# A change to a kernel

A Trainium2 kernel in raw Bass. Each change is traced through the code before it is run; then its result is given, and at the end why.

## The inputs

From the reference program:

~~~python
kernel_name = 'mk_prb_d2_jaxref_r8_62faa0'
~~~

The reference program's inputs, by name, type and shape:

~~~text
L0_attn_encoding: float32 [4, 1024, 128]
L0_attn_R: float32 [128, 128]
L0_ffn_gate_w: float32 [16, 128]
L0_ffn_w_gate: float32 [16, 128, 64]
L0_ffn_w_up: float32 [16, 128, 64]
L0_ffn_w_down: float32 [16, 64, 128]
L0_ffn_ws_gate: float32 [128, 64]
L0_ffn_ws_up: float32 [128, 64]
L0_ffn_ws_down: float32 [64, 128]
L1_attn_w_q: float32 [128, 128]
L1_attn_s_q: float32 []
L1_attn_b_q: float32 [128]
L1_attn_w_k: float32 [128, 128]
L1_attn_s_k: float32 []
L1_attn_b_k: float32 [128]
L1_attn_w_v: float32 [128, 128]
L1_attn_s_v: float32 []
L1_attn_b_v: float32 [128]
L1_attn_w_o: float32 [128, 128]
L1_attn_s_o: float32 []
L1_attn_b_o: float32 [128]
L1_ffn_g1: float32 [128]
L1_ffn_g2: float32 [128]
L1_ffn_w_down: float32 [128, 64]
L1_ffn_wq: float32 [64, 64]
L1_ffn_wk: float32 [64, 64]
L1_ffn_wv: float32 [64, 64]
L1_ffn_w_up: float32 [64, 128]
L1_ffn_router_w: float32 [128, 8]
L1_ffn_w1: float32 [8, 128, 256]
L1_ffn_w2: float32 [8, 256, 128]
L1_ffn_w3: float32 [8, 128, 256]
~~~

## The kernel

This version passes the check below. Parts that the changes do not touch are left out, as marked.

~~~python
from contextlib import ExitStack
import numpy as np
import concourse.bass as bass
from concourse import mybir
F32 = mybir.dt.float32
BF16 = mybir.dt.bfloat16
ALU = mybir.AluOpType
ACT = mybir.ActivationFunctionType
AX_X = mybir.AxisListType.X
P = 128
B, S, D = 4, 1024, 128
T = S // P
HALF = 512
HEADS = 16
PARTS = 3
HD = 8
HF = HD + 1
HDC = 4
HFC = HDC + 1
ROWS = PARTS * PARTS * HF
ROWSC = PARTS * PARTS * HFC
GH = 4
GROUPS = HEADS // GH
GR = GH * PARTS * HF
GRC = GH * PARTS * HFC
CW = P // GH
OC = GH * HF
MR = GH * PARTS
E0, M0 = 16, 64
E1, M1 = 8, 256
L = 64
C0 = (E0 + 1) * M0 // P + 1
C1 = E1 * M1 // P
CHUNKS = C0 + C1
STEPS = 2 * CHUNKS
EPS = 1e-5
ROUTE_SCALE = 2.5
ROUTE_EPS = 1e-20
NEG = -1e30
THETA = 10000.0
def constants():
# ... lines 42 to 68 left out
    rev0 = np.tile(E0 - np.arange(E0), (P, 1))
    rev1 = np.tile(E1 - np.arange(E1), (P, 1))
# ... lines 71 to 73 left out
    def __init__(self, eng, sem, base):
        self.eng, self.sem, self.base, self.n = eng, sem, base, 0
    def done(self, ins):
        ins.then_inc(self.sem, 1)
        self.n += 1
    def wait(self):
        self.eng.wait_ge(self.sem, self.base + self.n)
def build(nc, h):
    with ExitStack() as ctx:
        def sb(name, cols, dt=F32):
            return ctx.enter_context(nc.sbuf_tensor(name, [P, cols], dt))
        def sem(name):
            return ctx.enter_context(nc.semaphore(name))
# ... lines 87 to 91 left out
        for _ in range(4):
            picks.append(const_b[:, at:at + GH * P])
            at += GH * P
        pick_q, pick_k, pick_qc, pick_kc = picks
# ... lines 96 to 143 left out
        nmax0 = sb("nmax0", T)
        sum0 = sb("sum0", T)
        rsum = sb("rsum", T)
        routes = sb("routes", T * PARTS * CW, BF16)
        slot = lambda n: buf[:, n * S:(n + 1) * S]
        p0 = [slot(0), slot(1)]
        pT0 = slot(2)
        encR = slot(3)
        sg = [slot(4)[:, 0:HALF], slot(4)[:, HALF:]]
        gu = [slot(5)[:, 0:HALF], slot(5)[:, HALF:]]
        hid = [slot(6)[:, 0:HALF], slot(6)[:, HALF:]]
        yT = slot(7)
        routeT = slot(3)[:, 0:HALF].bitcast(BF16)
        rest = slot(0)
        small = slot(1)[:, 0:6 * T * E0]
        spin_a, spin_b = slot(1), slot(2)
        cT, qk_c, turned = slot(3), slot(4), slot(5)
        q_turn = slot(6)[0:GR, 0:HALF].bitcast(BF16)
        k_turn = slot(6)[0:GR, HALF:].bitcast(BF16)
        q_tok, k_tok, v_tok = (qkv[:, n * S:(n + 1) * S] for n in range(3))
        heads_out, heads_outT = q_tok, k_tok
        heads_c = v_tok[:, 0:T * L]
        heads_cT = v_tok[0:L, :]
        mT = k_tok[:, 0:HALF].bitcast(BF16)
        v_c = k_tok[:, HALF:]
        q_parts_c, k_parts_c = x_b[:].bitcast(BF16), xnT[:].bitcast(BF16)
        PC = T * GROUPS * GRC
        qpc = q_parts_c[:, 0:PC].rearrange("p (n a d) -> p n a d", a=PARTS, d=HFC)
        kpc = k_parts_c[:, 0:PC].rearrange("p (n a d) -> p n a d", a=PARTS, d=HFC)
        q_turn_c, k_turn_c = q_parts[0:GR, 0:S], q_parts[0:GR, S:2 * S]
        qp = q_parts[:].rearrange("p (n a d) -> p n a d", a=PARTS, d=HF)
        kp = k_parts[:].rearrange("p (n a d) -> p n a d", a=PARTS, d=HF)
        v_st = v_ones[:].rearrange("p (k j c) -> p k j c", j=GH, c=CW)
        mp = m_parts[:].rearrange("p (t j a) -> p t j a", a=PARTS, j=GH)
        rt = routes[:].rearrange("p (t a e) -> p t a e", a=PARTS, e=CW)
        ps = [ctx.enter_context(nc.psum_tensor(f"ps{n}", [P, S], F32)) for n in range(4)]
        names = """weights_in x_in out_stored setup_done var_ready std_ready tok_ready tokT_psum tokT_ready
        encr_psum encr_ready s0_psum max0_ready p0_ready pt_psum pt_ready o0_psum o0_used
        logit_psum shift1_ready e_ready route_ready rt_psum rt_ready gu_psum sg_ready gu_ready hid_ready down_done
        y_ready ytok_psum x1_ready qkv_psum qkv_used ct_psum ct_ready qkv_c_psum parts_ready parts_c_ready
        stack_psum stack_ready qc_psum qc_ready kc_psum kc_ready
        s_psum max_done m_steps m_split mt_psum mt_ready m_rows st_psum st_psum_causal p_ready p_ready_causal pv_done o_evac ot_psum
        norm_done v_staged proj_psum dve_steps rsum_done""".split()
        s = {n: sem(n) for n in names}
        block = ctx.enter_context(nc.Block())
        N_WEIGHTS = 21
        LOADED = 16 * N_WEIGHTS
        CREDIT = 2
        DVE_STEPS = 166
        M_STEPS = 5
        QKV_C_BANKS = (2, 3, 6, 7)
        PIECES = [[(j, t, half, lo, min(lo + HALF, (t + 1) * P if causal else S))
                   for j in range(GH) for t in range(T) for half, lo in enumerate(range(0, (t + 1) * P if causal else S, HALF))]
                  for causal in (False, True)]
        UNITS = [[(kc, j, max(kc * P, half * HALF) if causal else half * HALF, (half + 1) * HALF)
                  for kc in range(T) for j in range(GH) for half in range(2) if not (causal and kc * P >= (half + 1) * HALF)]
                 for causal in (False, True)]
        NP, NU = [len(p) for p in PIECES], [len(u) for u in UNITS]
        UNIT_BANKS, PIECE_BANKS = (0, 1, 2), (6, 7)
        LAST_BANKS = UNIT_BANKS + PIECE_BANKS
        SIDE_BANK = 3
        EARLY = 6
        def bank(n):
            return ps[n // 2][:, n % 2 * HALF:(n % 2 + 1) * HALF]
        def banks_of_units(kind, last):
            return LAST_BANKS if kind == 1 and last else UNIT_BANKS
        def piece_bank(kind, i):
            if kind == 1 or i < EARLY:
                return bank(PIECE_BANKS[i % 2]), 2
            return bank(((SIDE_BANK,) + PIECE_BANKS)[i % 3]), 3
        def side_bank(g, side):
            return bank(PIECE_BANKS[0] if (g, side) == (0, "k") else SIDE_BANK)
        TURNS = 2 * GH + 1
        def plan(kind, g):
            todo = [[] for _ in range(NU[kind])]
            def spread(items, lo, hi):
                for k, item in enumerate(items):
                    todo[lo + k * (hi - lo) // len(items)].append(item)
            if (kind, g) != (0, 0):
                spread([("values", 0), ("values", 1)], 1, 3)
                spread([("outputs", 0), ("outputs", 1)], 6, 8)
            stacks = {(0, 3): ((0, 8, 22), (1, 22, 61)), (1, 0): ((2, 8, 44),), (1, 1): ((3, 8, 44),)}
            for group, lo, hi in stacks.get((kind, g), ()):
                spread([("stack", group, m, side) for m in range(TURNS) for side in "qk"], lo, hi)
            if kind == 0:
                lo, hi, after = (2, 58, 0) if g < GROUPS - 1 else (23, 57, 1)
            else:
                lo, hi, after = 2, 41, 1
            if (kind, g) != (1, GROUPS - 1):
                spread([("piece", i) for i in range(NP[after])], lo, hi)
                todo[hi + 1].append(("maxima", 0))
            return todo
        ST_PSUM, P_READY = ("st_psum", "st_psum_causal"), ("p_ready", "p_ready_causal")
        def pieces_before(b, kind, g):
            return b * GROUPS * sum(NP) + kind * GROUPS * NP[0] + g * NP[kind]
        @block.sync
        def _(sp):
            loads = [(const_b[:], h["const_b"]), (const_f[:], h["const_f"]), (R_w[:], h["R"]), (gate0[:], h["gate0"]),
                     (wg0[:], h["wg0"]), (wu0[:], h["wu0"]), (wd0[:, 0:(C0 - 1) * D], h["wd0a"]), (wd0[0:M0, (C0 - 1) * D:], h["wd0b"]),
                     (wqkv[:], h["wqkv"]), (wo[:], h["wo"]), (scale4[:], h["scale4"].partition_broadcast(P)),
                     (bias4[:], h["bias4"].partition_broadcast(P)), (g1[:], h["g1"]), (g2[:], h["g2"].partition_broadcast(P)),
                     (w_down[:], h["w_down"]), (wqkv1[0:L, :], h["wqkv1"]), (w_up[0:L, :], h["w_up"]), (router[:], h["router"]),
                     (wg1[:], h["wg1"]), (wu1[:], h["wu1"]), (wd1[:], h["wd1"])]
            x_view = h["x"].rearrange("b (t p) d -> b p t d", p=P)
            out_view = h["out"].rearrange("b (t p) d -> b p t d", p=P)
            sp.dma_start(x_b[:].rearrange("p (t d) -> p t d", d=D), x_view[0]).then_inc(s["x_in"], 16)
            assert len(loads) == N_WEIGHTS
            for dst, src in loads:
                sp.dma_start(dst, src).then_inc(s["weights_in"], 16)
            def store(b):
                sp.wait_ge(s["x1_ready"], 2 * b + 2)
                sp.dma_start(out_view[bass.ds(b, 1)].rearrange("b p t d -> (b p) t d"),
                             res[:].rearrange("p (t d) -> p t d", d=D)).then_inc(s["out_stored"], 16)
            def max_rows(b):
                for kind, features in enumerate((HF, HFC)):
                    a = 2 * b + kind
                    with sp.Fori(0, GROUPS) as g:
                        sp.wait_ge(s["mt_ready"], a * GROUPS + g + 1)
                        for j in range(GH):
                            rows = slice(features - 1, features + 2 * PARTS * features, PARTS * features)
                            sp.dma_start(qT[rows, bass.ds((g * GH + j) * S, S)], mT[j * PARTS:(j + 1) * PARTS, :]).then_inc(s["m_rows"], 16)
            with sp.Fori(0, B - 1) as b:
                max_rows(b)
                sp.wait_ge(s["qc_psum"], (b + 1) * GROUPS * TURNS)
                sp.dma_start(x_b[:].rearrange("p (t d) -> p t d", d=D),
                             x_view[bass.ds(b + 1, 1)].rearrange("b p t d -> (b p) t d")).then_inc(s["x_in"], 16)
                store(b)
            max_rows(B - 1)
            store(B - 1)
            sp.wait_ge(s["out_stored"], 16 * B + 16)
        @block.gpsimd
        def _(pool):
            with pool.Fori(0, B) as b:
                for kind, (ready, values, hd) in enumerate((("parts_ready", v_tok, HD), ("parts_c_ready", v_c, HDC))):
                    a = 2 * b + kind
                    with pool.Fori(0, GROUPS) as g:
                        pool.wait_ge(s[ready], b + 1)
                        pool.wait_ge(s["pv_done"], CREDIT + (a * GROUPS + g) * T)
                        pool.tensor_copy(v_st[:, :, :, 0:hd], values.rearrange("p (t n) -> p t n", t=T)
                                         [:, :, bass.ds(g * GH * hd, GH * hd)].rearrange("p t (j c) -> p t j c", c=hd)).then_inc(s["v_staged"], 1)
        @block.vector
        def _(dve):
            dve.memset(v_ones[:], 0.0).then_inc(s["max_done"], CREDIT)
            dve.memset(routes[:], 0.0).then_inc(s["pv_done"], CREDIT)
            dve.memset(kp[:, :, 1:, HD:HF], 0.0).then_inc(s["norm_done"], CREDIT)
            dve.memset(kp[:, :, 0, HD:HF], 1.0).then_inc(s["kc_ready"], CREDIT)
            dve.memset(tops[:, 0:T], 0.0).then_inc(s["out_stored"], 16)
            dve.memset(tops[:, T:], 0.0).then_inc(s["stack_ready"], CREDIT)
            dve.wait_ge(s["max_done"], CREDIT)
            dve.wait_ge(s["pv_done"], CREDIT)
            dve.memset(rt[:, :, 0, E0:E0 + 1], 1.0).then_inc(s["setup_done"], 1)
            dve.memset(v_st[:, :, :, HD:HF], 1.0).then_inc(s["setup_done"], 1)
            dve.wait_ge(s["weights_in"], LOADED)
            dve.tensor_scalar(w_down[:], w_down[:], g1[:, 0:1], None, ALU.mult).then_inc(s["setup_done"], 1)
            def tiles(ap):
                return ap.rearrange("p (t c) -> p t c", t=T)
            with dve.Fori(0, B) as b:
# ... lines 301 to 317 left out
                def inverse_deviation(n):
                    dve.wait_ge(s["std_ready"], 4 * b + n + 1)
                    st.done(dve.reciprocal(rstd[:], var[:]))
                    st.wait()
                def layernorm(src, n):
                    statistics(src)
                    dve.tensor_scalar(var[:], variances, EPS, None, ALU.add).then_inc(s["var_ready"], 1)
                    inverse_deviation(n)
                    for t in range(T):
                        ins = dve.tensor_scalar(xn[:, t * D:(t + 1) * D], src[:, t * D:(t + 1) * D], means[:, t:t + 1],
                                                rstd[:, t:t + 1], ALU.subtract, ALU.mult)
                    ins.then_inc(s["tok_ready"], 1)
# ... lines 330 to 336 left out
                    def best(src, value, hot):
                        st.done(dve.tensor_reduce(value, src, AX_X, ALU.max))
                        st.wait()
                        st.done(dve.tensor_tensor(eq, src, wide(value), ALU.is_equal))
                        st.wait()
                        st.done(dve.tensor_tensor(key, eq, order, ALU.mult))
                        st.wait()
                        st.done(dve.tensor_reduce(col(4), key, AX_X, ALU.max))
                        st.wait()
                        st.done(dve.tensor_tensor(hot, key, wide(col(4)), ALU.is_equal))
                        st.wait()
# ... lines 348 to 369 left out
                def mixture(base, chunks, hid_rows):
                    for n in range(2 * chunks):
                        k = STEPS * b + base + n
                        m = hid_rows(n % chunks)
                        dve.wait_ge(s["sg_ready"], k + 1)
                        dve.tensor_tensor(gu[n % 2][0:m, :], sg[n % 2][0:m, :], ps[n % 2][0:m, HALF:], ALU.mult).then_inc(s["gu_ready"], 1)
                        if base + n >= 2:
                            dve.wait_ge(s["down_done"], k - 1)
                        dve.wait_ge(s["gu_ready"], k + 1)
                        dve.tensor_tensor(hid[n % 2][0:m, :], gu[n % 2][0:m, :], ps[3][0:m, (n % 2) * HALF:(n % 2 + 1) * HALF],
                                          ALU.mult).then_inc(s["hid_ready"], 1)
                def split(src_of, parts):
# ... lines 382 to 393 left out
                    return ins
                def piece(kind, g, i):
                    j, t, half, lo, hi = PIECES[kind][i]
                    dve.wait_ge(s["s_psum"], pieces_before(b, kind, g) + i + 1)
                    dve.tensor_reduce(nm[:, half, t, j:j + 1], piece_bank(kind, i)[0][:, 0:hi - lo],
                                      AX_X, ALU.max, negate=True).then_inc(s["max_done"], 1)
                nm = nmax[:].rearrange("p (h t j) -> p h t j", h=2, j=GH)
                def maxima(kind, g):
                    G = (2 * b + kind) * GROUPS + g
                    ms = Steps(dve, s["m_steps"], G * M_STEPS)
                    dve.wait_ge(s["max_done"], CREDIT + pieces_before(b, kind, g) + NP[kind])
                    m, r = nm[:, 0], m_rest[:].rearrange("p (t j) -> p t j", j=GH)
                    two = T // 2 if kind == 1 else 0
                    ms.done(dve.tensor_tensor(m[:, two:], m[:, two:], nm[:, 1, two:], ALU.min))
                    ms.wait()
# ... lines 409 to 418 left out
                    dve.wait_ge(s["mt_psum"], G + 1)
                    dve.tensor_copy(mT[0:MR, :], piece_bank(kind, NP[kind])[0][0:MR, :].bitcast(BF16)).then_inc(s["mt_ready"], 1)
                def stack_keys(g, m):
                    dve.wait_ge(s["kc_psum"], (b * GROUPS + g) * TURNS + m + 1)
                    if m == 0:
                        dst, src = k_turn_c, side_bank(g, "k")[0:GR, :].bitcast(BF16)
                    else:
                        at = g * GH * S + (m - 1) * HALF
                        dst, src = kT[:, at:at + HALF], side_bank(g, "k")
                    dve.tensor_scalar(dst, src, 1.0, None, ALU.mult).then_inc(s["kc_ready"], 1)
                def beside(kind, g, step):
                    G = (2 * b + kind) * GROUPS + g
                    after, later = (kind, g + 1) if step < GROUPS - 1 else (1, 0)
                    for what, *how in sum(plan(kind, step), []):
                        if what == "piece":
                            piece(after, later, how[0])
                        elif what == "maxima":
                            maxima(after, later)
                        elif what == "stack" and how[2] == "k":
                            stack_keys(how[0], how[1])
                        elif what == "outputs" and how[0] == 1:
                            outputs(G - 1, *((g - 1, kind) if step > 0 else (GROUPS - 1, 0)))
                def attentions():
                    for i in range(NP[0]):
                        piece(0, 0, i)
                    maxima(0, 0)
                    beside(0, 0, 0)
                    with dve.Fori(1, GROUPS - 1) as g:
                        beside(0, g, 1)
                    beside(0, GROUPS - 1, GROUPS - 1)
                    for g in range(GROUPS):
                        beside(1, g, g)
                    outputs((2 * b + 2) * GROUPS - 1, GROUPS - 1, 1)
                def outputs(G, g, kind):
                    hd, dst = ((HD, heads_out), (HDC, heads_c))[kind]
                    dve.wait_ge(s["ot_psum"], G + 1)
                    o = bank(SIDE_BANK)[:, 0:T * OC].rearrange("p (t j c) -> p t j c", j=GH, c=HF)
                    inv = rsum_g[:].rearrange("p (t j) -> p t j", j=GH)
                    dve.reciprocal(inv, o[:, :, :, HD]).then_inc(s["rsum_done"], 1)
                    dve.wait_ge(s["rsum_done"], G + 1)
                    dst = tiles(dst)[:, :, bass.ds(g * GH * hd, GH * hd)].rearrange("p t (j d) -> p t j d", d=hd)
                    dve.tensor_tensor(dst, o[:, :, :, 0:hd], inv.unsqueeze(3).to_broadcast([P, T, GH, hd]), ALU.mult).then_inc(s["norm_done"], 1)
# ... lines 461 to 481 left out
                top2(score.rearrange("p (t e) -> p t e", e=E0), E0, rev0, ROUTE_SCALE, ROUTE_EPS)
                mixture(0, C0, lambda c: P if c < C0 - 1 else M0)
                dve.wait_ge(s["ytok_psum"], 2 * b + 1)
                dve.wait_ge(s["o0_used"], b * T + T)
# ... lines 486 to 489 left out
                for t in range(T):
                    dve.wait_ge(s["qkv_psum"], T * b + t + 1)
                    for n, dst in enumerate((q_tok, k_tok, v_tok)):
                        ins = dve.scalar_tensor_tensor(dst[:, t * D:(t + 1) * D], bank(t % 2)[:, n * D:(n + 1) * D], scale4[:, n:n + 1],
                                                       bias4[:, n * D:(n + 1) * D], ALU.mult, ALU.add)
# ... lines 495 to 500 left out
                def rms(src, n):
                    statistics(src)
                    st.done(dve.tensor_tensor(var[:], means, means, ALU.mult))
                    st.wait()
                    dve.scalar_tensor_tensor(var[:], var[:], EPS, variances, ALU.add, ALU.add).then_inc(s["var_ready"], 1)
                    inverse_deviation(n)
# ... lines 507 to 522 left out
                over = lambda c: c.unsqueeze(2).to_broadcast([P, T, 2 * HEADS, 2])
                for out_half, (first, second, op) in enumerate(((cos, sin, ALU.subtract), (sin, cos, ALU.add))):
                    st.done(dve.tensor_tensor(left4, pairs[:, :, :, :, 0], over(first), ALU.mult))
                    st.done(dve.tensor_tensor(right4, pairs[:, :, :, :, 1], over(second), ALU.mult))
                    st.wait()
# ... lines 528 to 555 left out
                st.wait()
                dve.tensor_tensor(z, logits, wide1(tops[:, 0:T]), ALU.subtract).then_inc(s["shift1_ready"], 1)
                dve.wait_ge(s["e_ready"], 2 * b + 2)
                st.done(dve.tensor_reduce(tops[:, T:2 * T], z, AX_X, ALU.add))
                st.wait()
                st.done(dve.reciprocal(tops[:, 0:T], tops[:, T:2 * T]))
                st.wait()
                st.done(dve.tensor_tensor(prob, z, wide1(tops[:, 0:T]), ALU.mult))
                st.wait()
                top2(prob, E1, rev1, 1.0, 0.0)
                mixture(2 * C0, C1, lambda c: P)
                dve.wait_ge(s["ytok_psum"], 2 * b + 2)
                dve.tensor_tensor(res[:], x1[:], ps[0][:], ALU.add).then_inc(s["x1_ready"], 1)
                assert st.n == DVE_STEPS, st.n
        @block.scalar
        def _(act):
            act.wait_ge(s["weights_in"], LOADED)
            with act.Fori(0, B) as b:
                def root(n):
                    act.wait_ge(s["var_ready"], 4 * b + n + 1)
                    act.activation(var[:], var[:], ACT.Sqrt).then_inc(s["std_ready"], 1)
                def evacuate(n, dst, rows=P):
                    act.wait_ge(s["tokT_psum"], 5 * b + n + 1)
                    act.activation(dst[0:rows, :], ps[0][0:rows, :], ACT.Copy).then_inc(s["tokT_ready"], 1)
                def mixture(base, chunks, hid_rows):
                    for n in range(2 * chunks):
                        m = hid_rows(n % chunks)
                        act.wait_ge(s["gu_psum"], STEPS * b + base + n + 1)
                        act.activation(sg[n % 2][0:m, :], ps[n % 2][0:m, 0:HALF], ACT.Silu).then_inc(s["sg_ready"], 1)
                def leave(n):
                    act.wait_ge(s["down_done"], STEPS * b + (2 * C0, STEPS)[n])
                    act.activation(yT, ps[2][:], ACT.Copy).then_inc(s["y_ready"], 1)
                def routes_out(n):
                    act.wait_ge(s["rt_psum"], 2 * b + n + 1)
                    act.activation(routeT[0:PARTS * CW, :], ps[3][0:PARTS * CW, HALF:].bitcast(BF16), ACT.Copy).then_inc(s["rt_ready"], 1)
                def stacks(g):
                    for n in range(2 + 2 * GH):
                        act.wait_ge(s["stack_psum"], (b * GROUPS + g) * (2 + 2 * GH) + n + 1)
                        src = ps[n % 2 * 2]
                        if n < 2:
                            act.activation((q_turn, k_turn)[n], src[0:GR, 0:HALF].bitcast(BF16), ACT.Copy).then_inc(s["stack_ready"], 1)
                        else:
                            act.activation((qT, kT)[n % 2][:, bass.ds((g * GH + n // 2 - 1) * S, S)], src[:],
                                           ACT.Copy).then_inc(s["stack_ready"], 1)
                def stack_queries(g, m):
                    act.wait_ge(s["qc_psum"], (b * GROUPS + g) * TURNS + m + 1)
                    if m == 0:
                        dst, src = q_turn_c, bank(SIDE_BANK)[0:GR, :].bitcast(BF16)
                    else:
                        at = g * GH * S + (m - 1) * HALF
                        dst, src = qT[:, at:at + HALF], bank(SIDE_BANK)
                    act.activation(dst, src, ACT.Copy).then_inc(s["qc_ready"], 1)
                def outputs(G):
                    act.wait_ge(s["pv_done"], CREDIT + (G + 1) * T)
                    act.activation(o_sb[:], ps[2][:], ACT.Copy).then_inc(s["o_evac"], 1)
                def group(kind, g, step):
                    G = (2 * b + kind) * GROUPS + g
                    first = (b * GROUPS + g) * NU[kind]
                    todo = plan(kind, step)
                    banks = banks_of_units(kind, step == GROUPS - 1)
                    for i, (kc, j, lo, hi) in enumerate(UNITS[kind]):
                        if i == 4 and (kind, step) != (0, 0):
                            outputs(G - 1)
                        for what, *how in todo[i]:
                            if what == "stack" and how[2] == "q":
                                stack_queries(how[0], how[1])
                        act.wait_ge(s[ST_PSUM[kind]], first + i + 1)
                        if j == 0:
                            act.wait_ge(s["pv_done"], CREDIT + G * T + kc - 1)
                        act.activation(slot(kc % 2 * GH + j)[:, lo:hi], bank(banks[i % len(banks)])[:, 0:hi - lo], ACT.Exp,
                                       scale=SCALES[kind]).then_inc(s[P_READY[kind]], 1)
                SCALES = float(1.0 / np.sqrt(np.float32(HD))), float(1.0 / np.sqrt(np.float32(HDC)))
                def attentions():
                    group(0, 0, 0)
                    with act.Fori(1, GROUPS - 1) as g:
                        group(0, g, 1)
                    group(0, GROUPS - 1, GROUPS - 1)
                    for g in range(GROUPS):
                        group(1, g, g)
                    outputs((2 * b + 2) * GROUPS - 1)
                root(0)
                evacuate(0, xnT)
                act.wait_ge(s["encr_psum"], b + 1)
                act.activation(encR, ps[1][:], ACT.Copy).then_inc(s["encr_ready"], 1)
                for t in range(T):
                    act.wait_ge(s["max0_ready"], b * T + t + 1)
                    if t >= 2:
                        act.wait_ge(s["pt_psum"], b * T + t - 1)
                    act.activation(p0[t % 2][:, 0:(t + 1) * P], ps[t % 2][:, 0:(t + 1) * P], ACT.Exp, bias=nmax0[:, t:t + 1],
                                   accum_out=sum0[:, t:t + 1]).then_inc(s["p0_ready"], 1)
                act.wait_ge(s["logit_psum"], 2 * b + 1)
                act.activation(small[:, 0:T * E0], ps[3][:, 0:T * E0], ACT.Exp, scale=-1.0).then_inc(s["e_ready"], 1)
                routes_out(0)
                mixture(0, C0, lambda c: P if c < C0 - 1 else M0)
                leave(0)
                root(1)
                evacuate(1, xnT)
                act.wait_ge(s["ct_psum"], b + 1)
                act.activation(cT[0:L, :], ps[2][0:L, :], ACT.Copy).then_inc(s["ct_ready"], 1)
                stacks(0)
                root(2)
                with act.Fori(1, GROUPS) as g:
                    stacks(g)
                attentions()
                evacuate(2, heads_outT)
                evacuate(3, heads_cT, L)
                root(3)
                evacuate(4, xnT)
                act.wait_ge(s["shift1_ready"], b + 1)
                act.activation(small[:, 0:T * E1], small[:, 0:T * E1], ACT.Exp).then_inc(s["e_ready"], 1)
                routes_out(1)
                mixture(2 * C0, C1, lambda c: P)
                leave(1)
        @block.tensor
        def _(pe):
            pe.wait_ge(s["weights_in"], LOADED)
            pe.wait_ge(s["setup_done"], 3)
            with pe.Fori(0, B) as b:
                def turn(n, src, width=D):
                    for t in range(T):
                        dst, tile = ps[0][0:width, t * P:(t + 1) * P], src[:, t * width:(t + 1) * width]
                        ins = pe.transpose(dst, tile, ident_f) if width == D else pe.matmul(dst, tile, ident_f, start=True, stop=True)
                    ins.then_inc(s["tokT_psum"], 1)
                def mixture(which, base, chunks, hid_rows, wg, wu, wd, spread, xT):
                    def down(n):
                        half, c = n // chunks, n % chunks
                        m = hid_rows(c)
                        pe.wait_ge(s["hid_ready"], STEPS * b + base + n + 1)
                        pe.matmul(ps[2][:, half * HALF:(half + 1) * HALF], wd[0:m, c * D:(c + 1) * D], hid[n % 2][0:m, :],
                                  start=c == 0, stop=c == chunks - 1).then_inc(s["down_done"], 1)
                    for n in range(2 * chunks):
# ... lines 687 to 692 left out
                        pe.matmul(ps[n % 2][0:m, HALF:], wu[:, c * P:c * P + m], xT[:, tok], start=True, stop=True)
                        pe.matmul(ps[3][0:m, (n % 2) * HALF:(n % 2 + 1) * HALF], spread(c, m), routeT[0:PARTS * CW, tok],
                                  start=True, stop=True).then_inc(s["gu_psum"], 1)
                        if n >= 1:
# ... lines 697 to 702 left out
                def routes_in(n):
                    pe.wait_ge(s["route_ready"], 2 * b + n + 1)
                    dst = ps[3][:, HALF:].bitcast(BF16)
                    for t in range(T):
                        ins = pe.transpose(dst[0:PARTS * CW, t * P:(t + 1) * P], routes[:, t * PARTS * CW:(t + 1) * PARTS * CW], ident_b)
                    ins.then_inc(s["rt_psum"], 1)
                    pe.wait_ge(s["rt_ready"], 2 * b + n + 1)
                def turn_parts(parts, g, rows, dst):
                    for t in range(T):
                        at = (t * GROUPS + g) * rows
                        ins = pe.transpose(dst[0:GR, t * P:(t + 1) * P], parts[:, at:at + GR], ident_b)
                    return ins
                def stacks(g, n):
                    pe.wait_ge(s["stack_ready"], (b * GROUPS + g) * (2 + 2 * GH) + n - 1 + CREDIT)
                    dst = ps[n % 2 * 2]
                    if n < 2:
                        ins = turn_parts((q_parts, k_parts)[n], g, GR, dst[:, 0:HALF].bitcast(BF16))
                    else:
                        j = n // 2 - 1
                        for half in range(2):
                            ins = pe.matmul(dst[:, half * HALF:(half + 1) * HALF], (pick_q, pick_k)[n % 2][0:GR, j * P:(j + 1) * P],
                                            (q_turn, k_turn)[n % 2][:, half * HALF:(half + 1) * HALF], start=True, stop=True)
                    ins.then_inc(s["stack_psum"], 1)
                def stacks_c(g, m, side):
                    count = (b * GROUPS + g) * TURNS + m
                    if side == "q":
                        if m >= 1 or g >= 1:
                            pe.wait_ge(s["qc_ready"], count)
                        if g >= 1:
                            pe.wait_ge(s["kc_ready"], count + CREDIT)
                        parts, pick, turned_parts, done = q_parts_c, pick_qc, q_turn_c, "qc_psum"
                    else:
                        if g >= 1:
                            pe.wait_ge(s["qc_ready"], count + 1)
                        else:
                            pe.wait_ge(s["kc_ready"], count + CREDIT)
                        parts, pick, turned_parts, done = k_parts_c, pick_kc, k_turn_c, "kc_psum"
                    if m == 0:
                        ins = turn_parts(parts, g, GRC, side_bank(g, side).bitcast(BF16))
                    else:
                        j, half = (m - 1) // 2, (m - 1) % 2
                        ins = pe.matmul(side_bank(g, side), pick[0:GR, j * P:(j + 1) * P],
                                        turned_parts[:, half * HALF:(half + 1) * HALF], start=True, stop=True)
                    ins.then_inc(s[done], 1)
                def head(stacked, g, j):
                    return stacked[:, bass.ds((g * GH + j) * S, S)]
                def piece(kind, g, i):
                    j, t, half, lo, hi = PIECES[kind][i]
                    n = hi - lo
                    dst, gone = piece_bank(kind, i)
                    if i >= gone and not (kind == 0 and i == EARLY):
                        pe.wait_ge(s["max_done"], CREDIT + pieces_before(b, kind, g) + i - gone + 1)
                    ins = pe.matmul(dst[:, 0:n], head(qT, g, j)[:, t * P:(t + 1) * P], head(kT, g, j)[:, lo:hi], start=True, stop=True)
                    if kind == 1 and hi == (t + 1) * P:
                        ins = pe.matmul(dst[:, n - P:n], ident_b, mask_q, start=False, stop=True, skip_group_check=True)
                    ins.then_inc(s["s_psum"], 1)
                def maxima(kind, g):
                    pe.wait_ge(s["m_split"], (2 * b + kind) * GROUPS + g + 1)
                    dst = piece_bank(kind, NP[kind])[0][0:MR, :].bitcast(BF16)
                    for t in range(T):
                        ins = pe.transpose(dst[:, t * P:(t + 1) * P], m_parts[:, t * MR:(t + 1) * MR], ident_b)
                    ins.then_inc(s["mt_psum"], 1)
                def scores(kind, g, i, banks):
                    kc, j, lo, hi = UNITS[kind][i]
                    dst = bank(banks[i % len(banks)])
                    if i >= len(banks):
                        pe.wait_ge(s[P_READY[kind]], (b * GROUPS + g) * NU[kind] + i - len(banks) + 1)
                    ins = pe.matmul(dst[:, 0:hi - lo], head(kT, g, j)[:, kc * P:(kc + 1) * P], head(qT, g, j)[:, lo:hi], start=True, stop=True)
                    if kind == 1 and lo == kc * P:
                        ins = pe.matmul(dst[:, 0:P], ident_b, mask_k, start=False, stop=True, skip_group_check=True)
                    ins.then_inc(s[ST_PSUM[kind]], 1)
                def values(kind, g, kc, half):
                    lo, hi = max(kc * P if kind == 1 else 0, half * HALF), (half + 1) * HALF
                    if lo >= hi:
                        return
                    if kc == 0 and half == 0:
                        pe.wait_ge(s["v_staged"], (2 * b + kind) * GROUPS + g + 1)
                    done = sum(unit[0] <= kc for unit in UNITS[kind])
                    pe.wait_ge(s[P_READY[kind]], (b * GROUPS + g) * NU[kind] + done)
                    for j in range(GH):
                        ins = pe.matmul(ps[2][CW * j:CW * (j + 1), lo:hi], v_st[:, kc, j, :], slot(kc % 2 * GH + j)[:, lo:hi],
                                        start=kc == 0, stop=kc == T - 1, skip_group_check=True)
                    if half == 1:
                        ins.then_inc(s["pv_done"], 1)
                def outputs(G, half):
                    if half == 0:
                        pe.wait_ge(s["norm_done"], CREDIT + G)
                        pe.wait_ge(s["o_evac"], G + 1)
                    for t in range(half * T // 2, (half + 1) * T // 2):
                        ins = pe.matmul(bank(SIDE_BANK)[:, OC * t:OC * (t + 1)], o_sb[:, t * P:(t + 1) * P], pick_o, start=True, stop=True)
                    if half == 1:
                        ins.then_inc(s["ot_psum"], 1)
                def group(kind, g, step):
                    G = (2 * b + kind) * GROUPS + g
                    after, later = (kind, g + 1) if step < GROUPS - 1 else (1, 0)
                    before = (kind, g - 1) if step > 0 else (0, GROUPS - 1)
                    todo = plan(kind, step)
                    banks = banks_of_units(kind, step == GROUPS - 1)
                    pe.wait_ge(s["m_rows"], 16 * GH * (G + 1))
                    for i, (kc, j, lo, hi) in enumerate(UNITS[kind]):
                        if i == 0 and (kind, step) != (0, 0):
                            pe.wait_ge(s[P_READY[before[0]]], (b * GROUPS + before[1] + 1) * NU[before[0]])
                        scores(kind, g, i, banks)
                        if kc >= 1 and hi == S and j % 2 == 1:
                            values(kind, g, kc - 1, j // 2)
                        for what, *how in todo[i]:
                            if what == "values":
                                values(*before, T - 1, how[0])
                            elif what == "outputs":
                                outputs(G - 1, how[0])
                            elif what == "stack":
                                if how[1:] == [0, "q"]:
                                    pe.wait_ge(s["norm_done"], CREDIT + G)
                                stacks_c(*how)
                            elif what == "piece":
                                if how[0] == 0 and after == 1:
                                    pe.wait_ge(s["qc_ready"], (b * GROUPS + later + 1) * TURNS)
                                    pe.wait_ge(s["kc_ready"], (b * GROUPS + later + 1) * TURNS + CREDIT)
                                if how[0] == EARLY and after == 0 and step > 0:
                                    pe.wait_ge(s["norm_done"], CREDIT + G)
                                piece(after, later, how[0])
                            else:
                                maxima(after, later)
                def attentions():
                    pe.wait_ge(s["parts_ready"], b + 1)
                    each = 2 + 2 * GH
                    for n in range(each):
                        stacks(0, n)
                    pe.wait_ge(s["stack_ready"], CREDIT + b * GROUPS * each + each)
                    pe.wait_ge(s["parts_c_ready"], b + 1)
                    out = each
                    for i in range(NP[0]):
                        piece(0, 0, i)
                        while out - each < (GROUPS - 1) * each * (i + 1) // NP[0]:
                            stacks(out // each, out % each)
                            out += 1
                    maxima(0, 0)
                    pe.wait_ge(s["stack_ready"], CREDIT + (b + 1) * GROUPS * each)
                    group(0, 0, 0)
                    with pe.Fori(1, GROUPS - 1) as g:
                        group(0, g, 1)
                    group(0, GROUPS - 1, GROUPS - 1)
                    for g in range(GROUPS):
                        group(1, g, g)
                    values(1, GROUPS - 1, T - 1, 0)
                    values(1, GROUPS - 1, T - 1, 1)
                pe.wait_ge(s["tok_ready"], 3 * b + 1)
                turn(0, xn)
                pe.wait_ge(s["tokT_ready"], 5 * b + 1)
                for half in range(2):
                    ins = pe.matmul(ps[1][:, half * HALF:(half + 1) * HALF], R_w[:], xnT[:, half * HALF:(half + 1) * HALF], start=True, stop=True)
                ins.then_inc(s["encr_psum"], 1)
                pe.wait_ge(s["encr_ready"], b + 1)
                def scores0(t):
                    if t >= 2:
                        pe.wait_ge(s["p0_ready"], b * T + t - 1)
                    keys = (t + 1) * P
                    for lo in range(0, keys, HALF):
                        hi = min(keys, lo + HALF)
                        pe.matmul(ps[t % 2][:, lo:hi], encR[:, t * P:(t + 1) * P], xnT[:, lo:hi], start=True, stop=True)
                    pe.matmul(ps[t % 2][:, t * P:keys], ident_b, mask_q, start=False, stop=True, skip_group_check=True).then_inc(s["s0_psum"], 1)
                scores0(0)
                for t in range(T):
                    if t + 1 < T:
                        scores0(t + 1)
                    pe.wait_ge(s["p0_ready"], b * T + t + 1)
                    if t >= 1:
                        pe.wait_ge(s["pt_ready"], b * T + t)
                    for j in range(t + 1):
                        ins = pe.transpose(ps[2][:, j * P:(j + 1) * P], p0[t % 2][:, j * P:(j + 1) * P], ident_f)
                    ins.then_inc(s["pt_psum"], 1)
                    pe.wait_ge(s["pt_ready"], b * T + t + 1)
                    if t >= 2:
                        pe.wait_ge(s["o0_used"], b * T + t - 1)
                    for j in range(t + 1):
                        ins = pe.matmul(ps[3][:, (t % 2) * HALF:(t % 2) * HALF + D], pT0[:, j * P:(j + 1) * P], xn[:, j * D:(j + 1) * D],
                                        start=j == 0, stop=j == t)
# ... lines 880 to 884 left out
                routes_in(0)
                mixture(0, 0, C0, lambda c: P if c < C0 - 1 else M0, wg0, wu0, wd0,
                        lambda c, m: sel0[0:PARTS * CW, c * P:c * P + m], xnT)
                pe.wait_ge(s["tok_ready"], 3 * b + 2)
# ... lines 889 to 903 left out
                turn(2, heads_out)
                outputs((2 * b + 2) * GROUPS - 1, 0)
                outputs((2 * b + 2) * GROUPS - 1, 1)
                pe.wait_ge(s["tokT_ready"], 5 * b + 3)
                for t in range(T):
# ... lines 909 to 924 left out
def kernel(**inputs):
# ... lines 926 to 929 left out
    cb, cf = constants()
    side = lambda w: w.transpose(1, 0, 2).reshape(w.shape[1], -1)
    rows = lambda w: w.reshape(-1, P, D).transpose(1, 0, 2).reshape(P, -1)
    a = {
        "const_b": cb.astype(ml_dtypes.bfloat16), "const_f": cf,
        "x": i["L0_attn_encoding"], "R": i["L0_attn_R"], "gate0": i["L0_ffn_gate_w"].T,
        "wg0": np.concatenate([side(i["L0_ffn_w_gate"]), i["L0_ffn_ws_gate"]], axis=1),
        "wu0": np.concatenate([side(i["L0_ffn_w_up"]), i["L0_ffn_ws_up"]], axis=1),
        "wd0a": rows(i["L0_ffn_w_down"].reshape(-1, D)), "wd0b": i["L0_ffn_ws_down"],
        "wqkv": np.concatenate([i[f"L1_attn_w_{n}"].T for n in "qkv"], axis=1), "wo": i["L1_attn_w_o"].T,
        "scale4": np.stack([i[f"L1_attn_s_{n}"].reshape(()) for n in "qkvo"]),
        "bias4": np.concatenate([i[f"L1_attn_b_{n}"] for n in "qkvo"]),
        "g1": i["L1_ffn_g1"].reshape(D, 1), "g2": i["L1_ffn_g2"],
        "w_down": i["L1_ffn_w_down"], "wqkv1": np.concatenate([i[f"L1_ffn_w{n}"] for n in "qkv"], axis=1),
        "w_up": i["L1_ffn_w_up"], "router": i["L1_ffn_router_w"],
        "wg1": side(i["L1_ffn_w1"]), "wu1": side(i["L1_ffn_w3"]), "wd1": rows(i["L1_ffn_w2"].reshape(-1, D)),
    }
    nc = bacc.Bacc("TRN2", target_bir_lowering=False, num_devices=1)
    arrays, h = {}, {}
    for name, v in a.items():
        v = np.ascontiguousarray(v)
        arrays[f"in_{name}"] = v
        h[name] = nc.dram_tensor(f"in_{name}", v.shape, mybir.dt.from_np(v.dtype), kind="ExternalInput").ap()
    h["out"] = nc.dram_tensor("out_0", (B, S, D), F32, kind="ExternalOutput").ap()
# ... lines 954 to 957 left out
~~~

## The check

Each version is built for the chip and then run in the instruction-level simulator with its race detector on. The run must end, and the outputs must be finite and agree with the reference within bounds. A version can fail by a data race, a semaphore race, a deadlock, NaN or inf, wrong values, a read of memory that it has not written, or a refusal by the build. The simulator fills memory that was never written with NaN and refuses most reads of bytes that still belong to an earlier tile.

## Change 1, to the kernel above

~~~diff
--- before.py
+++ after.py
@@ -202,7 +202,7 @@
         UNIT_BANKS, PIECE_BANKS = (0, 1, 2), (6, 7)
         LAST_BANKS = UNIT_BANKS + PIECE_BANKS
         SIDE_BANK = 3
-        EARLY = 6
+        PRELUDE, EARLY = 10, 12
         def bank(n):
             return ps[n // 2][:, n % 2 * HALF:(n % 2 + 1) * HALF]
         def banks_of_units(kind, last):
@@ -215,23 +215,29 @@
             return bank(PIECE_BANKS[0] if (g, side) == (0, "k") else SIDE_BANK)
         TURNS = 2 * GH + 1
         def plan(kind, g):
-            todo = [[] for _ in range(NU[kind])]
+            todo = [[] for _ in range(NU[kind] + 1)]
             def spread(items, lo, hi):
                 for k, item in enumerate(items):
                     todo[lo + k * (hi - lo) // len(items)].append(item)
-            if (kind, g) != (0, 0):
-                spread([("values", 0), ("values", 1)], 1, 3)
-                spread([("outputs", 0), ("outputs", 1)], 6, 8)
-            stacks = {(0, 3): ((0, 8, 22), (1, 22, 61)), (1, 0): ((2, 8, 44),), (1, 1): ((3, 8, 44),)}
-            for group, lo, hi in stacks.get((kind, g), ()):
-                spread([("stack", group, m, side) for m in range(TURNS) for side in "qk"], lo, hi)
-            if kind == 0:
-                lo, hi, after = (2, 58, 0) if g < GROUPS - 1 else (23, 57, 1)
+            first, last = (kind, g) == (0, 0), (kind, g) == (1, GROUPS - 1)
+            after = kind if g < GROUPS - 1 else 1
+            pieces = [] if last else [("piece", i) for i in range(NP[after])]
+            end = [("values", 0), ("values", 1), ("outputs", 0), ("outputs", 1)] if not first else []
+            if (kind, g) == (0, GROUPS - 1):
+                ahead = [("stack", 0, m, side) for m in range(TURNS) for side in "qk"]
+                todo[0] = end[:2] + ahead[:2] + end[2:] + ahead[2:8]
+                spread(ahead[8:], 2, 14)
+                spread([("stack", 1, m, side) for m in range(TURNS) for side in "qk"], 15, 60)
+                spread(pieces, 15, 57)
+                todo[59].append(("maxima", 0))
             else:
-                lo, hi, after = 2, 41, 1
-            if (kind, g) != (1, GROUPS - 1):
-                spread([("piece", i) for i in range(NP[after])], lo, hi)
-                todo[hi + 1].append(("maxima", 0))
+                todo[0] = end[:1] + pieces[:2] + end[1:2] + pieces[2:6] + end[2:3] + pieces[6:8] + end[3:] + pieces[8:PRELUDE]
+                hi = (55, 41)[kind]
+                if kind == 1 and g < 2:
+                    spread([("stack", g + 2, m, side) for m in range(TURNS) for side in "qk"], 4, 44)
+                spread(pieces[PRELUDE:], 2, hi)
+                if pieces:
+                    todo[hi + 1].append(("maxima", 0))
             return todo
         ST_PSUM, P_READY = ("st_psum", "st_psum_causal"), ("p_ready", "p_ready_causal")
         def pieces_before(b, kind, g):
@@ -614,11 +620,11 @@
                     todo = plan(kind, step)
                     banks = banks_of_units(kind, step == GROUPS - 1)
                     for i, (kc, j, lo, hi) in enumerate(UNITS[kind]):
-                        if i == 4 and (kind, step) != (0, 0):
-                            outputs(G - 1)
                         for what, *how in todo[i]:
                             if what == "stack" and how[2] == "q":
                                 stack_queries(how[0], how[1])
+                            elif what == "outputs" and how[0] == 0:
+                                outputs(G - 1)
                         act.wait_ge(s[ST_PSUM[kind]], first + i + 1)
                         if j == 0:
                             act.wait_ge(s["pv_done"], CREDIT + G * T + kc - 1)
@@ -798,23 +804,28 @@
                     before = (kind, g - 1) if step > 0 else (0, GROUPS - 1)
                     todo = plan(kind, step)
                     banks = banks_of_units(kind, step == GROUPS - 1)
-                    pe.wait_ge(s["m_rows"], 16 * GH * (G + 1))
-                    for i, (kc, j, lo, hi) in enumerate(UNITS[kind]):
-                        if i == 0 and (kind, step) != (0, 0):
-                            pe.wait_ge(s[P_READY[before[0]]], (b * GROUPS + before[1] + 1) * NU[before[0]])
-                        scores(kind, g, i, banks)
-                        if kc >= 1 and hi == S and j % 2 == 1:
-                            values(kind, g, kc - 1, j // 2)
+                    for i in range(NU[kind] + 1):
+                        if i == 1:
+                            pe.wait_ge(s["m_rows"], 16 * GH * (G + 1))
+                        if i >= 1:
+                            kc, j, lo, hi = UNITS[kind][i - 1]
+                            scores(kind, g, i - 1, banks)
+                            if kc >= 1 and hi == S and j % 2 == 1:
+                                values(kind, g, kc - 1, j // 2)
                         for what, *how in todo[i]:
                             if what == "values":
                                 values(*before, T - 1, how[0])
                             elif what == "outputs":
                                 outputs(G - 1, how[0])
                             elif what == "stack":
+                                if how[:] == [0, 0, "k"]:
+                                    pe.wait_ge(s["mt_ready"], G + 1)
                                 if how[1:] == [0, "q"]:
                                     pe.wait_ge(s["norm_done"], CREDIT + G)
                                 stacks_c(*how)
                             elif what == "piece":
+                                if how[0] == 0:
+                                    pe.wait_ge(s["mt_ready"], G + 1)
                                 if how[0] == 0 and after == 1:
                                     pe.wait_ge(s["qc_ready"], (b * GROUPS + later + 1) * TURNS)
                                     pe.wait_ge(s["kc_ready"], (b * GROUPS + later + 1) * TURNS + CREDIT)
~~~

### Trace

1. The hunks, in order.
 - `PRELUDE, EARLY = 10, 12`: moves the point where score pieces start rotating over banks 3, 6, 7.
 - `plan`: one more slot (`NU+1`). Values, outputs, stack items and pieces are reordered, with many now in `todo[0]`.
 - Scalar `group`: `outputs(G-1)` now runs where the plan lists `("outputs", 0)`, no longer at i == 4.
 - Tensor `group`: unit i-1 is scored at slot i, `todo[0]` runs before any score, the `m_rows` wait moves to i == 1, and the `P_READY[before]` wait goes. New `mt_ready` waits stand before stack (0,0,"k") and before piece 0.

2. Slot alignment between engines. Tensor at slot i scores unit i-1 and then does `todo[i]`. Scalar does `todo[i]` and then the Exp of unit i. Both put `todo[i]` between units i-1 and i. Slot NU is visited by the tensor engine only; do items land there? For kind 0, NU = 8·4·2 = 64 and the highest slots used are 59 (group 3) and 56. For kind 1, NU = 48 (kc 0–3 give 8 each, kc 4–7 give 4 each) and the highest is 43. Nothing lands in slot NU, so nothing is dropped.

3. Piece banks with EARLY = 12. Pieces 10 and 11 use banks 6 and 7. Piece 12 gives 12 % 3 = 0, bank 3. Piece 13 uses bank 6 and waits for 13-3+1 = 11 maxima, which covers piece 10. Piece 14 uses bank 7 and waits for 12, which covers piece 11. Piece 12 is exempt from the `max_done` wait; is bank 3 free? For kind 0 steps 1 and 2, `if how[0] == EARLY and after == 0 and step > 0` waits `norm_done`, and it sits in slot 2 or later, after outputs in slot 0. For step 0, bank 3 last held piece 63 of group 0, read before `maxima`, and the piece 0 wait on `mt_ready` follows that. Closed.

4. Piece 0 in bank 6 ahead of the `m_rows` wait. The transposed maxima sit in `piece_bank(kind, NP)`: 64 % 3 = 1 gives bank 6, and 48 % 2 = 0 gives bank 6. The vector copy to `mT` increments `mt_ready`, and the new `pe.wait_ge(s["mt_ready"], G + 1)` orders piece 0 behind it. Some lines of `maxima` are left out, but this copy and its increment are printed. The maxima rows in `qT` belong to the current group, while the pieces read the next group's heads. Closed.

5. The removed `P_READY[before]` wait. It protected the score banks 0, 1, 2 from the preceding group's Exp reads. For every group but the first, `todo[0]` holds `values(*before, T-1, 1)`, which waits `P_READY` for `done` = all NU units. With kind 1, half 0 has lo = 896 ≥ 512 and returns early, but half 1 does wait. It precedes unit 0. Closed.

6. Groups (0,1) and (0,2), `todo[0]` by hand: values 0, pieces 0–1, values 1, pieces 2–5, outputs 0, pieces 6–7, outputs 1, pieces 8–9. Scalar waits `pv_done` for the previous group, raised by values 1 before outputs 0, and then raises `o_evac`. Tensor outputs 0 waits `o_evac >= G`, and `norm_done >= CREDIT + G - 1`, because its argument is G-1. Vector handles pieces 0–7, then `outputs(G-1)`, in the same order. These groups drain: after (0,1), outputs(0) is done and `norm_done` = 3; after (0,2), outputs(1) is done and `norm_done` = 4.

7. Group (0,3), b = 0, so G = 3. The list is `end[:2] + ahead[:2] + end[2:] + ahead[2:8]`: values 0, values 1, stack (0,0,"q"), stack (0,0,"k"), outputs 0, outputs 1, then stack m = 1..3. For stack (0,0,"q"), `how[1:] == [0, "q"]` holds, so tensor executes `pe.wait_ge(s["norm_done"], CREDIT + G)`, that is 2 + 3 = 5. Who raises it to 5? The printed increments are the initial memset (+CREDIT = 2) and one per vector `outputs(G, g, kind)`. Outputs(0) and outputs(1) give 4. The fifth is outputs(2), belonging to this very `todo[0]`.

8. Can vector run outputs(2) without the tensor engine passing that wait? It begins with `dve.wait_ge(s["ot_psum"], G + 1)`, that is 3. `ot_psum` is raised only by tensor `outputs` with half 1, once per group: it stands at 2 after group 2. The third comes from `("outputs", 1)`, which stands after both stack items in the same tensor instruction stream. Vector is also held earlier: its first item there is `stack_keys(0, 0)`, waiting `kc_psum >= 1`, which follows the stuck wait. Scalar is held at `qc_psum >= 1` in `stack_queries(0, 0)`, before its `outputs(2)`. Each engine has its own instruction stream, as the Trainium skill's big-picture page says, so a wait at the head of the tensor stream is not bypassed by later items. In the earlier plan outputs stood in slots 6–7 and the stack began at slot 8, so the same wait was satisfiable.

9. Could a left-out line raise `norm_done`? Tensor `outputs` guards bank 3 with `CREDIT + G`, exactly one step per group, which matches the printed increments. Nothing printed supplies another one.

10. Remaining places. Stack (0,1,"q") rewrites bank 3 right after outputs 1, with only `qc_ready >= 1` before it, while vector may still read bank 3 in `outputs`; the `norm_done` wait covers only m = 0. That would be a possible bank 3 race, but it lies behind the stuck wait and is never reached. In (1,0) and (1,1), stack (2,0,"q") and (3,0,"q") come at slot 4, after outputs in slot 0, so their `norm_done` waits can be met.

11. Weighing. The first fault met, on every schedule, is in the first batch at group (0,3): tensor waits for `norm_done` = 5 while its own later outputs item is the only way to get it, and scalar and vector wait on tensor. The possible race on bank 3 comes later in program order. The forecast is that the run stops there with engines waiting on each other.

Verdict before the run: it deadlocks (chance of passing: 3 in 100).

### Result

The version deadlocked.

~~~text
DeadlockException: Deadlock detected!
simulate(): machine quiescent with 23 timeline(s) still parked — deadlock:
  core 0 I-11544: parked on SemWait { wait: SyncWait { sync_type: semaphore, id: 150, ant_name: Some("mt_ready"), wait_mode: sem_ge_reg, wait_value: None, wait_reg: Some("SP_tmp_152") }, receive_overhead_ns: 0 }
  core 0 I-11567: parked on SemWait { wait: SyncWait { sync_type: semaphore, id: 156, ant_name: Some("pv_done"), wait_mode: sem_ge_reg, wait_value: None, wait_reg: Some("Pool_tmp_393") }, receive_overhead_ns: 8 }
  core 0 I-1941: parked on SemWait { wait: SyncWait { sync_type: semaphore, id: 143, ant_name: Some("kc_psum"), wait_mode: sem_ge_reg, wait_value: None, wait_reg: Some("DVE_tmp_1938") }, receive_overhead_ns: 7 }
  core 0 I-4285: parked on SemWait { wait: SyncWait { sync_type: semaphore, id: 141, ant_name: Some("qc_psum"), wait_mode: sem_ge_reg, wait_value: None, wait_reg: Some("Activation_tmp_4282") }, receive_overhead_ns: 8 }
  core 0 I-8397: parked on SemWait { wait: SyncWait { sync_type: semaphore, id: 159, ant_name: Some("norm_done"), wait_mode: sem_ge_reg, wait_value: None, wait_reg: Some("PE_tmp_8394") }, receive_overhead_ns: 29 }
[cut]
~~~

## Trying a fix

Step 7 found it: the message's PE timeline, parked on `norm_done`, is that wait; `qc_psum` (Activation) and `kc_psum` (DVE) are parked behind it, as in step 8. Moving group 0's wait to turn 1, behind the outputs, also closes step 10's bank 3 race.

~~~diff
--- before.py
+++ after.py
@@ -821,5 +821,5 @@
                                 if how[:] == [0, 0, "k"]:
                                     pe.wait_ge(s["mt_ready"], G + 1)
-                                if how[1:] == [0, "q"]:
+                                if how[1:] == [int(how[0] == 0), "q"]:
                                     pe.wait_ge(s["norm_done"], CREDIT + G)
                                 stacks_c(*how)
~~~

Turn 0 into bank 3 needs no new wait: the `EARLY` wait of the group before covers outputs(1), and `maxima` follows piece 63. Outputs 0 waits `o_evac`, raised after the scalar copy of turn 0. Turn 1 then waits for `norm_done` with outputs already issued; stack groups 1 to 3 keep their wait. The risk is a hidden race in left-out lines or in the order around `m_split`; the printed order looks closed. Chance of passing: 86 in 100.

The patched version passed the check.

The run confirms that the batch finishes with the wait at turn 1 of stack group 0; it was not run on a chip. The patch cures the fault: the wait can now be met and still covers vector's reads of bank 3. It keeps turn 0 ahead of the outputs and gives up no part of the change. Change 1 itself had no bank 3 race for the patch to close: its wait at turn 0 stood ahead of every later turn on the tensor engine and counted vector's `outputs` of the group before. Turn 1 would race only if that wait were dropped and not moved, and that was not run. That piece 63 is read before turn 0 rests on the left-out lines that raise `m_split`.

## Why change 1 failed

The rule, from the code's own order, is that a wait must not precede, on its own engine, the item that enables the increment it counts. Before the change, outputs sat in slots 6 and 7 and stack group 0 began at slot 8, so the wait for `CREDIT + G` could be met and covered every turn. A chip would hang too, by the same counts (not run).

The trace in hindsight. The forecast of the deadlock was right. Steps 7 and 8 decided it.

Step 2 is false in "and the highest is 43". For kind 1 `hi` is 41, so `todo[hi + 1]` puts the maxima in slot 42; the stack items end at 4 + 17·40//18 = 41. Also false there is "Slot NU is visited by the tensor engine only": vector's `beside` flattens the whole plan with `sum(plan(kind, step), [])`, slot NU included, so only the scalar engine leaves that slot out. The conclusion that slot NU stays empty holds.

Step 9 leaned on left-out lines raising nothing; the message, with the tensor engine parked on `norm_done`, fits that. Step 10 is false in "with only `qc_ready >= 1` before it" and in "the `norm_done` wait covers only m = 0". The tensor engine takes its waits in order, so had the wait at turn 0 passed, `norm_done` at 5 would have shown vector's `outputs(2)` done before turn 1 too.

To carry over. When a change reorders work items on one engine, check for each wait in the list whether the increment it needs depends, through other engines, on an item now placed later in that same list.
